# A change to a kernel

A Trainium2 kernel in Tile for eight cores. Each change is traced through the code before it is run; then its result is given, and at the end why.

## The inputs

From the reference program:

~~~python
kernel_name = 'mk_rec_standalone_d1_rec_r8_c98735'
_drawn_inputs = setup_float32
def setup_float32(seed: int=0):
    np.random.seed(seed)
    _w = jnp.asarray
    def _rec_inputs():
        import jax
        import jax.numpy as jnp
        _rk = jax.random.key(0)
        r_white_features = jax.random.uniform(jax.random.fold_in(_rk, 1), (512, 5120), jnp.float32, 0.0, 1)
        r_black_features = jax.random.uniform(jax.random.fold_in(_rk, 2), (512, 5120), jnp.float32, 0.0, 1)
        return (r_white_features, r_black_features)
    r_white_features, r_black_features = _rec_inputs()
    def _L0_rec_setup():
        import jax, jax.numpy as jnp
        import numpy as np
        FEATURE_SIZE = 5120
        FIRST_HIDDEN = 512
        HALF = FIRST_HIDDEN // 2
        SECOND_HIDDEN = 32
        BATCH = 512
        def _clipped_relu(x):
            return jnp.clip(x, 0.0, 1.0)
        key = jax.random.key(0)
        ks = jax.random.split(key, 10)
        inp = {'white_features': jax.random.uniform(ks[0], (BATCH, FEATURE_SIZE), dtype=jnp.float32), 'black_features': jax.random.uniform(ks[1], (BATCH, FEATURE_SIZE), dtype=jnp.float32), 'w_in': jax.random.normal(ks[2], (HALF, FEATURE_SIZE), dtype=jnp.float32) * 0.1, 'b_in': jnp.zeros((HALF,), dtype=jnp.float32), 'w_h1': jax.random.normal(ks[3], (SECOND_HIDDEN, FIRST_HIDDEN), dtype=jnp.float32) * 0.1, 'b_h1': jnp.zeros((SECOND_HIDDEN,), dtype=jnp.float32), 'w_h2': jax.random.normal(ks[4], (SECOND_HIDDEN, SECOND_HIDDEN), dtype=jnp.float32) * 0.1, 'b_h2': jnp.zeros((SECOND_HIDDEN,), dtype=jnp.float32), 'w_out': jax.random.normal(ks[5], (1, SECOND_HIDDEN), dtype=jnp.float32) * 0.1, 'b_out': jnp.zeros((1,), dtype=jnp.float32)}
        return inp
    _L0_rec_all = _L0_rec_setup()
    _L0_rec_in = {k: v for k, v in _L0_rec_all.items() if k in ('w_in', 'b_in', 'w_h1', 'b_h1', 'w_h2', 'b_h2', 'w_out', 'b_out')}
    del _L0_rec_all
    return {'r_white_features': r_white_features, 'r_black_features': r_black_features, 'L0_rec_w_in': _L0_rec_in['w_in'], 'L0_rec_b_in': _L0_rec_in['b_in'], 'L0_rec_w_h1': _L0_rec_in['w_h1'], 'L0_rec_b_h1': _L0_rec_in['b_h1'], 'L0_rec_w_h2': _L0_rec_in['w_h2'], 'L0_rec_b_h2': _L0_rec_in['b_h2'], 'L0_rec_w_out': _L0_rec_in['w_out'], 'L0_rec_b_out': _L0_rec_in['b_out']}
def setup_float32(seed=0):
    import zlib
    import numpy as np
    out = dict(_drawn_inputs(seed))
    spreads = {'L0_rec_b_in': (0.0, 0.1), 'L0_rec_b_h1': (0.0, 0.1), 'L0_rec_b_h2': (0.0, 0.1)}
    factors = {}
    for name, (base, spread) in spreads.items():
        noise = np.random.default_rng([zlib.crc32(name.encode()), seed]).standard_normal(out[name].shape)
        drawn = base * np.exp(spread * noise) if base else spread * noise
        out[name] = jnp.asarray(drawn.astype(out[name].dtype))
    for name, factor in factors.items():
        out[name] = (out[name] * factor).astype(out[name].dtype)
    return out
def setup_inputs():
    return {k: jnp.asarray(v).astype(jnp.bfloat16) for k, v in setup_float32(0).items()}
~~~

## The kernel

This version passes the check below.

~~~python
import contextlib
from concourse import mybir
def input_shard_spec():
    k8 = ("core_a", "core_b", "hbm")
    return {
        "r_white_features": (None, k8),
        "r_black_features": (None, k8),
        "L0_rec_w_in": (None, k8),
    }
def kernel(tc, ins, outs):
    nc = tc.nc
    bf, f32 = mybir.dt.bfloat16, mybir.dt.float32
    A = mybir.AluOpType
    E = mybir.EngineType
    srcs = (ins["r_white_features"], ins["r_black_features"])
    w_in, b_in = ins["L0_rec_w_in"], ins["L0_rec_b_in"]
    w_h1, b_h1 = ins["L0_rec_w_h1"], ins["L0_rec_b_h1"]
    w_h2, b_h2 = ins["L0_rec_w_h2"], ins["L0_rec_b_h2"]
    w_out, b_out = ins["L0_rec_w_out"], ins["L0_rec_b_out"]
    out = outs[0]
    with (
        tc.sbuf_pool(name="sb", bufs=1) as sb,
        tc.psum_pool(name="ps", bufs=1) as ps,
    ):
        wS = sb.tile([64, 4, 320], bf, name="wS")
        wR = sb.tile([128, 640], bf, name="wR")
        xS = [sb.tile([128, 4, 320], bf, name=f"xS{u}") for u in range(4)]
        wT = sb.tile([128, 2, 5, 128], f32, name="wT")
        xT = [sb.tile([128, 5, 128], f32, name=f"xT{u}") for u in range(4)]
        wTb = wT[:].rearrange("p s c m -> p (s c m)").bitcast(bf).rearrange("p (s c m e) -> p s c m e", s=2, c=5, e=2)
        xTb = [x[:].rearrange("p c m -> p (c m)").bitcast(bf).rearrange("p (c m e) -> p c m e", c=5, e=2) for x in xT]
        send = [sb.tile([128, 2, 256], bf, name=f"send{i}") for i in range(3)]
        send += [sb.tile([128, 2, n], bf, name=f"send{i}") for i, n in ((3, 128), (4, 80), (5, 48))]
        recv = [sb.tile([128, 2, 256], bf, name=f"recv{i}") for i in range(3)]
        recv += [sb.tile([128, 2, 128], bf, name="recv3")]
        last = sb.tile([128, 352], bf, name="last")
        res = sb.tile([32, 2], bf, name="res")
        prod = [sb.tile([32, 32], f32, name=f"prod{t}") for t in range(2)]
        every = sb.tile([1, 2, 8, 32], bf, name="every")
        warm = sb.tile([128, 512], bf, name="warm")
        scr = sb.tile([128, 1], bf, name="scr")
        gap = sb.tile([1, 1], bf, name="gap")
        e0 = sb.tile([128, 32], bf, name="e0")
        bias = sb.tile([128, 384], bf, name="bias")
        eye = sb.tile([128, 8, 16], bf, name="eye")
        eye32 = sb.tile([128, 128], f32, name="eye32")
        sel = sb.tile([128, 16], bf, name="sel")
        h1_sb = sb.tile([128, 512], bf, name="h1_sb")
        seen = sb.tile([128, 8], bf, name="seen")
        h2_sb = sb.tile([32, 32], bf, name="h2_sb")
        wo_sb = sb.tile([33, 33], bf, name="wo_sb")
        w1T = sb.tile([128, 4, 128], bf, name="w1T")
        w2T = sb.tile([33, 32], bf, name="w2T")
        w2f = sb.tile([33, 32], f32, name="w2f")
        w2p = sb.tile([128, 32], bf, name="w2p")
        low, base, top = [sb.tile([33, 32], f32, name=n) for n in ("low", "base", "top")]
        lsum, lev = [sb.tile([33, 1], f32, name=n) for n in ("lsum", "lev")]
        actA = sb.tile([128, 2, 2, 32], bf, name="actA")
        actM = sb.tile([128, 3, 32], bf, name="actM")
        actB = sb.tile([128, 32], bf, name="actB")
        a1 = [sb.tile([128, 128], bf, name=f"a1_{t}") for t in range(2)]
        pwarm = ps.tile([128, 512], f32, name="pD")
        pw = [(ps.tile([128, 2, 128], f32, name=n), c0, c1) for n, c0, c1 in (("pE", 0, 2), ("pC0", 2, 4), ("pC1", 4, 5))]
        pair = [ps.tile([128, 2, 512], f32, name="pA") for _ in range(3)]
        pa = [[pair[0][:, v, 0:256] for v in range(2)], [ps.tile([128, 256], f32, name=f"pB{v}")[:] for v in range(2)],
              [pair[1][:, v, 0:256] for v in range(2)]]
        pa3 = [[ps.tile([128, n], f32, name=f"p{k}{v}")[:] for v in range(2)] for k, n in (("B", 128), ("C", 80))]
        pa3 += [[pair[2][:, v, 0:48] for v in range(2)]]
        def flip(S, T, c0=0, c1=5):
            nc.vector.transpose(
                T[:, c0:c1].rearrange("p c (b r) -> p b c r", r=32),
                S[:].rearrange("p b k -> p (b k)").bitcast(f32)
                .rearrange("p (b r c) -> p b c r", b=4, r=32)[:, :, c0:c1],
            )
        def clip(o, i):
            nc.vector.tensor_scalar(o, i, 0.0, 1.0, op0=A.max, op1=A.min)
        halves = (slice(0, 64), slice(64, 128))
        def load_w(eng, k):
            eng.dma_start(out=wS[k * 32:(k + 1) * 32],
                          in_=w_in[0:128, k * 320:(k + 1) * 320].rearrange("(b r) k -> r b k", r=32))
        def load_x(eng, u, g):
            t, c = divmod(u, 2)
            v, k = divmod(g, 2)
            eng.dma_start(out=xS[u][g * 32:(g + 1) * 32],
                          in_=srcs[c][t * 256:(t + 1) * 256, k * 320:(k + 1) * 320]
                          .rearrange("(b r v) k -> v r b k", r=32, v=2)[v])
        with contextlib.ExitStack() as stack:
            stack.enter_context(tc.manual_schedule(engines={E.PE, E.DVE, E.Activation, E.SP, E.Pool}))
            nc.vector.memset(warm[:], 0.0)
            nc.vector.memset(eye32[:], 0.0)
            nc.vector.memset(bias[:], 0.0)
            nc.vector.memset(bias[0:1, 256:384].rearrange("o (h f) -> o h f", h=2)[:, :, 32:33], 1.0)
            nc.vector.memset(h1_sb[:], 0.0)
            early = [(wS, 1), (xS[0], 3), (xS[1], 3), (xS[1], 2), (xS[3], 3)]
            for n, (S, g) in enumerate(early):
                if S is wS:
                    load_w(nc.gpsimd, g)
                    nc.gpsimd.affine_select(out=eye32[:], in_=eye32[:], pattern=[[-1, 128]], base=0, channel_multiplier=1,
                                            compare_op=A.not_equal, fill=1.0)
                else:
                    load_x(nc.gpsimd, xS.index(S), g)
            nc.sync.dma_start(out=wR[:], in_=w_in[128:256, :])
            load_w(nc.sync, 0)
            for u in range(4):
                for g in range((3, 2, 4, 3)[u]):
                    load_x(nc.sync, u, g)
            nc.sync.dma_start(out=bias[0:1, 0:256], in_=b_in[:].unsqueeze(0))
            nc.sync.dma_start(out=wo_sb[:, 0:32], in_=w_out[:, :].broadcast_to([33, 32]))
            nc.sync.dma_start(out=wo_sb[:, 32:33], in_=b_out[:].unsqueeze(0).broadcast_to([33, 1]))
            nc.sync.dma_start(out=h2_sb[:], in_=w_h2[:, :])
            nc.sync.dma_start(out=w2T[32:33, :], in_=b_h2[:].unsqueeze(0))
            nc.sync.dma_start(out=h1_sb[0:32, :], in_=w_h1[:, :])
            for col in (256, 320):
                nc.sync.dma_start(out=bias[0:1, col:col + 32], in_=b_h1[:].unsqueeze(0))
            nc.vector.memset(e0[:], 0.0)
            nc.vector.memset(e0[0:1, :], 1.0)
            nc.vector.memset(w1T[:], 0.0)
            nc.vector.memset(w2p[:], 0.0)
            for t in range(2):
                nc.vector.memset(a1[t][:], 0.0)
            nc.scalar.copy(scr[:], warm[:, 0:1])
            def keep_warm(*columns):
                for n in columns:
                    nc.tensor.matmul(pwarm[:, :n], warm[:, :128], warm[:, :n], start=True, stop=True)
            def copy_w(src, v, s, c0, c1):
                nc.scalar.copy(wT[halves[v], s, c0:c1], src)
            keep_warm(512, 512, 512, 512, 256)
            words = wR[:].bitcast(f32).rearrange("p (r c) -> p c r", c=5)
            for o, c0, c1 in pw:
                for c in range(c0, c1):
                    nc.tensor.transpose(o[64:128, c - c0], words[:, c], eye32[:])
            keep_warm(512, 128)
            for c0, c1 in ((0, 2), (2, 5)):
                flip(wS, wT[0:64, 0], c0, c1)
            for v, s in ((1, 0), (0, 1)):
                copy_w(pw[0][0][64:128, 0:2], v, s, 0, 2)
            copy_w(wT[0:64, 0, 0:2], 1, 1, 0, 2)
            for v, s in ((1, 0), (0, 1)):
                for o, c0, c1 in pw[1:]:
                    copy_w(o[64:128, 0:c1 - c0], v, s, c0, c1)
            nc.gpsimd.tensor_copy(wT[64:128, 1, 2:5], wT[0:64, 0, 2:5])
            for i, (S, g) in enumerate(early):
                nc.gpsimd.tensor_copy(seen[g * 32:(g + 1) * 32, i:i + 1], S[g * 32:(g + 1) * 32, 0, 0:1])
            cc = stack.enter_context(tc.collective(
                replica_groups=[list(range(8))], shared_outs=[r[:] for r in recv] + [last[:], every[:]], sems=4))
            nc.vector.tensor_copy(eye[:].rearrange("p g a -> p (g a)"), eye32[:])
            for u in range(4):
                if u == 3:
                    with nc.allow_low_precision("0/1 selector"):
                        nc.vector.tensor_reduce(out=sel[:], in_=eye[:].rearrange("p g a -> p a g"),
                                                axis=mybir.AxisListType.X, op=A.add)
                for c0, c1 in {0: ((0, 1), (1, 3), (3, 5)), 3: ((0, 2), (2, 4), (4, 5))}.get(u, ((0, 2), (2, 5))):
                    flip(xS[u], xT[u], c0, c1)
            wo = wo_sb[:, 0:32]
            nc.vector.tensor_scalar(low[:], wo, 0.0, None, op0=A.min)
            nc.vector.tensor_reduce(out=lsum[:], in_=low[:], axis=mybir.AxisListType.X, op=A.add)
            nc.vector.tensor_scalar(lev[:], lsum[:], wo_sb[:, 32:33], 1.0 / 32, op0=A.add, op1=A.mult)
            nc.vector.transpose(w2T[0:32, :], h2_sb[:])
            def arrived(inst, n=None):
                for send_inst in cc.triggers[:n]:
                    tc.declare_no_dep(inst.ins, send_inst.ins, reason="the arrivals include this core's own")
                return inst
            def exchange(dst, src, sem, split=False):
                if split:
                    return cc.remote_dma_broadcast_einops(dst, src, remote_sem=cc.sems[sem],
                                                          rearrange="R (S a) v f -> S (R a) v f", sizes={"a": 16})
                return cc.remote_dma_broadcast_einops(dst, src.rearrange("p v f -> p (v f)"), remote_sem=cc.sems[sem],
                                                      rearrange="R (S a) f -> S (R a) f", sizes={"a": 16})
            ends, middle = last[:].rearrange("p (b f) -> p b f", f=176)[:, :, 0:80], last[:, 80:176]
            incs = [0] * 3
            for u in range(3):
                for i in range(10):
                    c, e = divmod(i, 2)
                    for v, h in enumerate(halves):
                        nc.tensor.matmul(pa[u][v].rearrange("p (s m) -> p s m", s=2), xTb[u][h, c, :, e], wTb[h, :, c, :, e],
                                         start=(i == 0), stop=(i == 9))
                if u == 1:
                    for v in range(2):
                        nc.scalar.copy(send[u][:, v], pa[u][v])
                else:
                    nc.scalar.copy(send[u][:], pair[u // 2][:, :, 0:256])
                incs[u // 2] += exchange(recv[u][:].rearrange("p v f -> p (v f)"), send[u][:], u // 2)
                if u == 1:
                    nc.gpsimd.memset(gap[:], 0.0)
                    arrived(cc.wait_inc(cc.sems[0], incs[0], acquire=[recv[0][:], recv[1][:]]))
            for n, (j, m0, size) in enumerate(((0, (0, 0), 128), (1, (0, 48), 80), (1, (80, 0), 48))):
                for i in range(10):
                    c, e = divmod(i, 2)
                    for v, h in enumerate(halves):
                        nc.tensor.matmul(pa3[n][v], xTb[3][h, c, :, e], wTb[h, j ^ v, c, m0[v]:m0[v] + size, e],
                                         start=(i == 0), stop=(i == 9))
                if n == 2:
                    nc.vector.tensor_copy(send[5][:, :, 32:48], pair[2][:, :, 32:48])
                    nc.scalar.copy(send[5][:, :, 0:32], pair[2][:, :, 0:32])
                else:
                    nc.scalar.copy(send[3 + n][:, 0], pa3[n][0])
                    nc.vector.tensor_copy(send[3 + n][:, 1], pa3[n][1])
                if n == 2:
                    nc.vector.tensor_tensor(w2f[:], w2T[:], wo, op=A.mult)
                    nc.vector.tensor_scalar(base[:], low[:], -1.0, lev[:], op0=A.mult, op1=A.add)
                    nc.vector.tensor_tensor(w2f[32:33, :], w2f[32:33, :], base[32:33, :], op=A.add)
                    nc.vector.scalar_tensor_tensor(top[:], wo, 0.0, base[:], op0=A.max, op1=A.add)
                    nc.vector.tensor_copy(w2p[0:33, :], w2f[:])
                dst = (recv[3][:].rearrange("p v f -> p (v f)"), ends, middle)[n]
                sem = 1 if n == 0 else 2
                incs[sem] += exchange(dst, send[3 + n][:], sem, n == 1)
                if n == 0:
                    nc.gpsimd.memset(gap[:], 0.0)
                    arrived(cc.wait_inc(cc.sems[1], incs[1], acquire=[recv[2][:], recv[3][:]]))
            nc.gpsimd.memset(gap[:], 0.0)
            arrived(cc.wait_inc(cc.sems[2], incs[2], acquire=[ends, middle]))
            def bias_mm(o, col, n, start):
                nc.tensor.matmul(o, bias[:, col:col + 128], e0[:, :n], start=start, stop=False, skip_group_check=True)
            def add_mm(o, l, r):
                return nc.tensor.matmul(o, l, r, start=False, stop=True, skip_group_check=True)
            def bank(shape, name):
                return ps.tile(shape, f32, name=name)
            pactA = bank([128, 2, 2, 32], "pD")
            for c in range(2):
                for j in range(2):
                    bias_mm(pactA[:, c, j], j * 128, 32, c == 0 and j == 0)
            for c in range(2):
                for s in range(2):
                    for v in range(2):
                        arrived(add_mm(pactA[:, c, s ^ v, v:32:2], recv[c][:, v, s * 128:(s + 1) * 128], sel[:]))
            clip(actA[:], pactA[:])
            nc.vector.tensor_tensor(w2p[64:97, :], w2f[:], w2p[0:33, :], op=A.subtract)
            pw1 = bank([128, 4, 32], "pE")
            for i in range(4):
                nc.tensor.matmul(pw1[:, i], h1_sb[:, i * 128:(i + 1) * 128], eye[:].rearrange("p g a -> p (g a)")[:, 0:32],
                                 start=True, stop=True)
            nc.scalar.copy(w1T[:].rearrange("p c (h f) -> p c h f", h=2)[:, :, :, 0:32], pw1[:].unsqueeze(2).broadcast_to([128, 4, 2, 32]))
            pactM = bank([128, 3, 32], "pB0")
            pactB = bank([128, 32], "pB1")
            for i in range(3):
                bias_mm(pactM[:, i], i % 2 * 128, 32, i == 0)
            bias_mm(pactB[:], 128, 32, True)
            ph1 = [bank([128, 32], n) for n in ("pC0", "pC1")]
            ph2 = [bank([128, 32], n) for n in ("pD", "pE")]
            for s in range(2):
                for v in range(2):
                    arrived(add_mm(pactM[:, s ^ v, v:32:2], recv[2][:, v, s * 128:(s + 1) * 128], sel[:]))
            for v in range(2):
                arrived(add_mm(pactM[:, 2, v:32:2], recv[3][:, v], sel[:]))
            for t in range(2):
                bias_mm(ph1[t][:], 256, 32, True)
            clip(actM[:], pactM[:])
            for v in range(2):
                arrived(add_mm(pactB[:, v:32:2], last[:, v * 128:(v + 1) * 128], sel[:]))
            clip(actB[:], pactB[:])
            for c in range(2):
                for j in range(2):
                    add_mm(ph1[0][:], w1T[:, c * 2 + j, :], actA[:, c, j])
            clip(a1[0][:, 0:32], ph1[0][:])
            for i in range(3):
                add_mm(ph1[1][:], w1T[:, i, :], actM[:, i])
            add_mm(ph1[1][:], w1T[:, 3, :], actB[:])
            clip(a1[1][:, 0:32], ph1[1][:])
            for t in range(2):
                nc.tensor.matmul(ph2[t][:], a1[t][:], w2p[:], start=True, stop=True)
                nc.vector.scalar_tensor_tensor(prod[t][:], ph2[t][0:32, :], lev[0:32, :], top[0:32, :], op0=A.max, op1=A.min,
                                               accum_out=res[:, t:t + 1])
            inc = cc.remote_dma_broadcast_einops(every[:], res[:].unsqueeze(1), remote_sem=cc.sems[3],
                                                 repeat="R p u t -> S u t R p")
            nc.gpsimd.memset(gap[:], 0.0)
            arrived(cc.wait_inc(cc.sems[3], inc, acquire=[every[:]]))
        store = nc.sync.dma_start(out=out[:, :].rearrange("(o n) u -> o (n u)", o=1),
                                  in_=every[:].rearrange("o t r p -> o (t r p)"))
        arrived(store)
        nc.sync.clobber_nop([nc.sync.lower_ap(s[:]) for s in send + [res]])
        nc.sync.keepalive_nop([nc.sync.lower_ap(r[:]) for r in recv + [last, every]])
~~~

## The check

Each version is built for the chip and then run in the instruction-level simulator with its race detector on. The run must end, and the outputs must be finite and agree with the reference within bounds. A version can fail by a data race, a semaphore race, a deadlock, NaN or inf, wrong values, a read of memory that it has not written, or a refusal by the build. The simulator fills memory that was never written with NaN and refuses most reads of bytes that still belong to an earlier tile. Tile gives a tile its slot at its first write; tiles of one tag take their slots in the order in which the code first writes them, while other ready work may be reordered; a deadlock over slots is found when the kernel is built.

## Change 1, to the kernel above

~~~diff
--- before.py
+++ after.py
@@ -190,8 +190,9 @@
                         nc.tensor.matmul(pa3[n][v], xTb[3][h, c, :, e], wTb[h, j ^ v, c, m0[v]:m0[v] + size, e],
                                          start=(i == 0), stop=(i == 9))
                 if n == 2:
-                    nc.vector.tensor_copy(send[5][:, :, 32:48], pair[2][:, :, 32:48])
-                    nc.scalar.copy(send[5][:, :, 0:32], pair[2][:, :, 0:32])
+                    tail = nc.vector.tensor_copy(send[5][:, :, 32:48], pair[2][:, :, 32:48])
+                    head = nc.scalar.copy(send[5][:, :, 0:32], pair[2][:, :, 0:32])
+                    tc.declare_no_dep(head.ins, tail.ins, reason="columns 0..32 and 32..48 of each half")
                 else:
                     nc.scalar.copy(send[3 + n][:, 0], pa3[n][0])
                     nc.vector.tensor_copy(send[3 + n][:, 1], pa3[n][1])
~~~

### Trace

1. The diff has one hunk, in the `n == 2` pass of the last projection loop. The two evacuation copies get the names `tail` (VectorE) and `head` (ScalarE). A new line, `tc.declare_no_dep(head.ins, tail.ins, ...)`, touches the pair of accesses to `pair[2]` (PSUM, tag `pA`) and `send[5]` (SBUF). No shape, index, tag, semaphore or instruction count changes.

2. New names. `tail` and `head` are assigned on the lines directly before their use, inside the same branch, so both exist. Neither is used elsewhere. The form `.ins` is the one `arrived` uses: `tc.declare_no_dep(inst.ins, send_inst.ins, ...)`, with the later instruction first. Here `head` is the later one in code and also comes first, so the call takes away the edge by which `head` would follow `tail`.

3. Is the SBUF side of the claim true? `send[5]` is `[128, 2, 48]` bf16. `tail` writes columns 32..47 of each half, `head` columns 0..31. Per partition, half 0 occupies bytes 0..95: `head` takes 0..63 and `tail` 64..95. Half 1 begins at 96: `head` takes 96..159 and `tail` 160..191. No byte is shared, so the stated reason holds for the destination.

4. Now the source. `pair[2]` is `[128, 2, 512]` f32, 4096 bytes per partition. A bank is 2048 bytes, so v = 0 is one bank and v = 1 the next. `tail` reads `pair[2][:, :, 32:48]`: bytes 128..191 of each bank. `head` reads `pair[2][:, :, 0:32]`: bytes 0..127 of each. The bytes are disjoint, but both instructions visit the same two banks on all 128 partitions, hence all four quadrants.

5. Do two reads of one bank need an order? The Trainium skill's PSUM page says that a ScalarE read and a VectorE read of one bank × quadrant at once raise `PSUM_COLLISION`, even at disjoint columns, and that the readers mostly get wrong data. Disjoint columns therefore do not make the pair independent. An edge between the engines is required.

6. Does something else supply the order? Trace what each copy waits for. Both need the n = 2 matmuls into `pa3[2]`, which is `pair[2][:, v, 0:48]`; their last trips are i = 9 for v = 0 and v = 1. That releases both copies at the same point.

7. Queue neighbours at n = 2. On VectorE the instruction before `tail` is the n = 1 `tensor_copy(send[4][:, 1], pa3[1][1])`, from `pC1`. On ScalarE the instruction before `head` is `copy(send[4][:, 0], pa3[1][0])`, from `pC0`. These are different banks, neither waits on the other, and both finish from n = 1 matmuls. Neither carries a ScalarE wait on `tail`.

8. What follows on the two queues? On VectorE come `w2f`, `base`, `top` and `w2p`, which have no ScalarE input. The next ScalarE work is the `w1T` copy from `pw1`, after `head`. Thus nothing between the two copies makes one await the other; the dropped edge was the only one joining them.

9. Do the instructions overlap in practice? They start from the same matmul completion. `tail` reads 2 × 16 elements and `head` 2 × 32 per partition, both short, but the start is common and each visits v = 0 first. Even if latencies separated them in one run, nothing orders them.

10. The send. `exchange(dst, send[3 + n][:], sem, ...)` reads all of `send[5]`, so it depends on both copies separately. The declared pair does not remove either of those edges. Increments into `cc.sems[2]` and the following `wait_inc` are unchanged, so no semaphore fault appears. All 48 columns are still written, so no unwritten read appears.

11. Slot reuse. `pair[2]` is the last `pA` tile; the later banks use `pD`, `pE`, `pB0`, `pB1`, `pC0`, `pC1`. No later tile writes over those two banks while a copy may be running.

12. Weighing: the SBUF writes are clean, and the build has no evident reason to refuse. The fault is the pair of unordered reads by ScalarE and VectorE of both banks of `pair[2]`, met at n = 2. A race detector that counts bank conflicts is expected to report it before any value is compared. The remaining doubt is whether the declaration also removes the bank-level edge; as printed, it names exactly that pair. Forecast: a data race in the form of a PSUM bank conflict.

Verdict before the run: it fails with a data race (chance of passing: 10 in 100).

### Result

The version failed with a data race.

~~~text
concourse.bass_interp.WorkerRaceCondition: Worker process crashed during simulation: 1 (exit code 1), 2 (exit code 1), 3 (exit code 1), 4 (exit code 1), 5 (exit code 1), 6 (exit code 1), 7 (exit code 1), 8 (exit code 1)
Worker 1 raised bass_rust.PsumBankConflict: PSUM bank conflict (core 0): DVE READ(pA_158) and the earlier Activation READ(pA_158) both use PSUM bank 4, partitions 0-31, and nothing orders them: the earlier instruction is Activation instruction #15 and engine DVE is only synchronized with Activation instructions through #12. Two engines may not access one 2048-byte PSUM bank within the same 32-partition quadrant at the same time, reads included and whether or not their bytes overlap (here partitions 0-127 on Activation and 0-127 on DVE): the bank is one single-ported RAM per partition and the h [cut]
Prior Instruction I-393 : ACT TensorCopy wait:S[PE_88]>=132 out=[dt.bfloat16@send5_116_set:[[96, 128], [48, 2], [1, 32]]] in=[dt.float32@pA_158_set:[[1024, 128], [512, 2], [1, 32]]]  update:S[Activation_88]++1 layer=timed_kernel
Current Instruction I-392 : DVE TensorCopy wait:S[PE_88]>=132 out=[dt.bfloat16@send5_116_set+32:[[96, 128], [48, 2], [1, 16]]] in=[dt.float32@pA_158_set+32:[[1024, 128], [512, 2], [1, 16]]]  update:S[DVE_88]++1 layer=timed_kernel
Prior Instruction Traceback:
File "kernel.py", line 194, in kernel
head = nc.scalar.copy(send[5][:, :, 0:32], pair[2][:, :, 0:32])
~~~

## Trying a fix

Steps 4 to 8 found this: bank 4, `pA_158`, belongs to `pair[2]`, read by `tail` (I-392, DVE) and `head` (I-393, Activation #15). Both wait only for `PE_88` >= 132. Without an edge, the two engines may not share a bank × quadrant; a split that follows v gives each its own bank.

~~~diff
--- before.py
+++ after.py
@@ -191,7 +191,7 @@
                                          start=(i == 0), stop=(i == 9))
                 if n == 2:
-                    tail = nc.vector.tensor_copy(send[5][:, :, 32:48], pair[2][:, :, 32:48])
-                    head = nc.scalar.copy(send[5][:, :, 0:32], pair[2][:, :, 0:32])
-                    tc.declare_no_dep(head.ins, tail.ins, reason="columns 0..32 and 32..48 of each half")
+                    tail = nc.vector.tensor_copy(send[5][:, 1], pair[2][:, 1, 0:48])
+                    head = nc.scalar.copy(send[5][:, 0], pair[2][:, 0, 0:48])
+                    tc.declare_no_dep(head.ins, tail.ins, reason="halves 0 and 1: separate banks and separate columns")
                 else:
                     nc.scalar.copy(send[3 + n][:, 0], pa3[n][0])
~~~

Each v of `pair[2]` fills one 2048-byte bank, so `head` reads only the first and `tail` only the second. Their writes fill bytes 0..95 and 96..191 of `send[5]`, all 48 columns of both halves, and the send still waits for both. The declaration now covers a pair that shares nothing. The new risk is a copy starting while TensorE finishes the other half, but that half is another bank. No count or space changes, so a pass is expected. Chance of passing: 93 in 100.

The patched version was refused by the build.

~~~text
(Matmult: I-214)Source Kernel "test_kernel:timed_kernel"File "kernel.py",line 131 [INTERNAL_ERROR] [NCC_IBIR151] PSUM partition on transpose matrix multiplication outputs must be 0, got partition 64 instead! - Please open a support ticket at https:/issues/new. You may also be able to obtain more information using the 'XLA_IR_DEBUG' and 'XLA_HLO_DEBUG' environment variables.
~~~

### A second try, on top of the first

The bank conflict is not reported this time, but the build stopped the version, so the run does not show whether the first patch cured it. The new message names Matmult I-214 at line 131 and NCC_IBIR151: a transpose on TensorE must write PSUM from partition 0, and this one starts at 64. That is `nc.tensor.transpose(o[64:128, c - c0], words[:, c], eye32[:])`, the only TensorE transpose; neither change 1 nor the first patch touches it. Each `words[:, c]` is 128 × 64, so its transpose has 64 rows and fits `o[0:64]`. Its readers, the `copy_w` calls on `pw[0][0][64:128, 0:2]` and `o[64:128, 0:c1 - c0]`, must move with it. A plain matmul could alter the packed bf16 pairs, so the transpose stays and only its rows move.

~~~diff
--- before.py
+++ after.py
@@ -129,14 +129,14 @@
             for o, c0, c1 in pw:
                 for c in range(c0, c1):
-                    nc.tensor.transpose(o[64:128, c - c0], words[:, c], eye32[:])
+                    nc.tensor.transpose(o[0:64, c - c0], words[:, c], eye32[:])
             keep_warm(512, 128)
             for c0, c1 in ((0, 2), (2, 5)):
                 flip(wS, wT[0:64, 0], c0, c1)
             for v, s in ((1, 0), (0, 1)):
-                copy_w(pw[0][0][64:128, 0:2], v, s, 0, 2)
+                copy_w(pw[0][0][0:64, 0:2], v, s, 0, 2)
             copy_w(wT[0:64, 0, 0:2], 1, 1, 0, 2)
             for v, s in ((1, 0), (0, 1)):
                 for o, c0, c1 in pw[1:]:
-                    copy_w(o[64:128, 0:c1 - c0], v, s, c0, c1)
+                    copy_w(o[0:64, 0:c1 - c0], v, s, c0, c1)
             nc.gpsimd.tensor_copy(wT[64:128, 1, 2:5], wT[0:64, 0, 2:5])
             for i, (S, g) in enumerate(early):
~~~

All five transposes now write from partition 0, and both kinds of `copy_w` read the same 64 rows. The destinations in `wT` stay as they were; ScalarE already copies between the two halves in both directions. The banks, tags and counts do not change, and later groups in those banks open with a start flag. What remains is that the simulator has not yet run the split copies, and that the build might refuse something else. Chance of passing: 84 in 100.

The patched version passed the check.

The patched version passed, so the build accepts both hunks and the simulator finds no conflict in the split copies; it was not run on a chip. The patch cures the fault and gives up the 32/16 column split: each engine now copies 48 columns of one half. "must write PSUM from partition 0" is too strong: the kernel at the top passed with `o[64:128, c - c0]`. The need for that hunk is not proven.

## Why change 1 failed

The Trainium skill's PSUM page and the first message give the rule: two engines may not be in one bank × quadrant at once, reads included. In the passing kernel the dependency that Tile tracked between the two copies protected these lines. The page measured a ScalarE read against a VectorE read raising `PSUM_COLLISION` with mostly wrong data, so on a chip the copied values could be wrong whenever the copies overlap (not run).

The build's refusal after the first try is another matter. Its rule, as worded, is that a TensorE transpose writes PSUM from partition 0. The refused line stands unchanged in the kernel that passed, so change 1 did not bring it in, and the runs do not show why one build accepted it and another refused it.

The trace in hindsight. Steps 4 to 6 decided it: two banks visited by both engines, reads colliding without shared bytes, and one common matmul release. Steps 3, 4 and 8 hold as recounted.

Step 12's doubt, "whether the declaration also removes the bank-level edge", rested on unseen builder behaviour; the result settles that it does. Whether the two copies overlap in time on a chip, as step 9 asks, was not measured; the detector needs only the missing order. The patched version keeps a declaration, now over copies in separate banks.

To carry over. When a dependency between the PSUM accesses of two different engines is waived, compare the 2048-byte banks and 32-partition quadrants that the two operands visit. If they share a bank × quadrant, something else must order them; disjoint columns are not enough, even for two reads.
